# A change to a kernel

A Trainium2 kernel in Tile for eight cores. Each change is traced through the code before it is run; then its result is given, and at the end why.

## The reference

~~~python
import numpy as np
import jax
import jax.numpy as jnp
def _softmax(x, axis=-1):
    return jax.nn.softmax(x, axis=axis)
def _gelu(x):
    return jax.nn.gelu(x, approximate=True)
def _silu(x):
    return jax.nn.silu(x)
def _sigmoid(x):
    return jax.nn.sigmoid(x)
def _layernorm(x, axis=-1, eps=1e-05):
    m = jnp.mean(x, axis=axis, keepdims=True)
    v = jnp.var(x, axis=axis, keepdims=True)
    return (x - m) / jnp.sqrt(v + eps)
def _scatter_add(tgt, idx, src, axis=0):
    return tgt.at[idx].add(src)
def _segment_sum(src, seg, n):
    return jax.ops.segment_sum(src, seg, n)
kernel_name = 'mk_seq_preln_d1_jaxref_r8_c1e600'
def setup_float32(seed: int=0):
    np.random.seed(seed)
    _w = jnp.asarray
    def _L0_attn_setup():
        import jax, jax.numpy as jnp
        import numpy as np
        import math
        N_HEADS = 16
        def _rope_tables(seq_len, head_dim):
            pos = jnp.arange(seq_len, dtype=jnp.float32)
            freqs = jnp.exp(jnp.arange(0, head_dim, 2, dtype=jnp.float32) * (-math.log(10000.0) / head_dim))
            angles = pos[:, None] * freqs[None, :]
            cos_emb = jnp.zeros((seq_len, head_dim), jnp.float32).at[:, 0::2].set(jnp.cos(angles))
            sin_emb = jnp.zeros((seq_len, head_dim), jnp.float32).at[:, 1::2].set(jnp.sin(angles))
            return (cos_emb, sin_emb)
        key = jax.random.key(0)
        ks = jax.random.split(key, 5)
        B, S, D = (2, 256, 128)
        scale = 1.0 / math.sqrt(D)
        return {'x': jax.random.normal(ks[0], (B, S, D), jnp.float32), 'Wq': jax.random.normal(ks[1], (D, D), jnp.float32) * scale, 'Wk': jax.random.normal(ks[2], (D, D), jnp.float32) * scale, 'Wv': jax.random.normal(ks[3], (D, D), jnp.float32) * scale, 'Wo': jax.random.normal(ks[4], (D, D), jnp.float32) * scale}
    _L0_attn_in = _L0_attn_setup()
    def _L0_ffn_setup():
        import jax, jax.numpy as jnp
        import numpy as np
        B, S, H, F, E = (4, 256, 128, 512, 8)
        key = jax.random.key(0)
        ks = jax.random.split(key, 8)
        s = 1.0 / np.sqrt(H)
        sf = 1.0 / np.sqrt(F)
        return {'x': jax.random.normal(ks[0], (B, S, H), jnp.float32), 'wr': jax.random.uniform(ks[1], (H, E), jnp.float32, -s, s), 'br': jax.random.uniform(ks[2], (E,), jnp.float32, -s, s), 'w1': jax.random.uniform(ks[3], (E, H, F), jnp.float32, -s, s), 'b1': jax.random.uniform(ks[4], (E, F), jnp.float32, -s, s), 'w2': jax.random.uniform(ks[5], (E, F, H), jnp.float32, -sf, sf), 'b2': jax.random.uniform(ks[6], (E, H), jnp.float32, -sf, sf)}
    _L0_ffn_in = _L0_ffn_setup()
    _d = {'L0_attn_x': _L0_attn_in['x'], 'L0_attn_Wq': _L0_attn_in['Wq'], 'L0_attn_Wk': _L0_attn_in['Wk'], 'L0_attn_Wv': _L0_attn_in['Wv'], 'L0_attn_Wo': _L0_attn_in['Wo'], 'L0_ffn_wr': _L0_ffn_in['wr'], 'L0_ffn_br': _L0_ffn_in['br'], 'L0_ffn_w1': _L0_ffn_in['w1'], 'L0_ffn_b1': _L0_ffn_in['b1'], 'L0_ffn_w2': _L0_ffn_in['w2'], 'L0_ffn_b2': _L0_ffn_in['b2']}
    _x0 = _d['L0_attn_x']
    _d['L0_attn_x'] = jax.random.normal(jax.random.fold_in(jax.random.key(0), 1), (4, 1024, 128), dtype=_x0.dtype)
    del _x0
    return _d
def reference_float32(L0_attn_x, L0_attn_Wq, L0_attn_Wk, L0_attn_Wv, L0_attn_Wo, L0_ffn_wr, L0_ffn_br, L0_ffn_w1, L0_ffn_b1, L0_ffn_w2, L0_ffn_b2):
    def _L0_attn_ref(x, Wq, Wk, Wv, Wo):
        import jax, jax.numpy as jnp
        import numpy as np
        import math
        N_HEADS = 16
        def _rope_tables(seq_len, head_dim):
            pos = jnp.arange(seq_len, dtype=jnp.float32)
            freqs = jnp.exp(jnp.arange(0, head_dim, 2, dtype=jnp.float32) * (-math.log(10000.0) / head_dim))
            angles = pos[:, None] * freqs[None, :]
            cos_emb = jnp.zeros((seq_len, head_dim), jnp.float32).at[:, 0::2].set(jnp.cos(angles))
            sin_emb = jnp.zeros((seq_len, head_dim), jnp.float32).at[:, 1::2].set(jnp.sin(angles))
            return (cos_emb, sin_emb)
        B, S, D = x.shape
        H = N_HEADS
        hd = D // H
        q = (x @ Wq.T).reshape(B, S, H, hd)
        k = (x @ Wk.T).reshape(B, S, H, hd)
        v = (x @ Wv.T).reshape(B, S, H, hd)
        cos_emb, sin_emb = _rope_tables(S, hd)
        cos = cos_emb[None, :, None, :]
        sin = sin_emb[None, :, None, :]
        q = q * cos - jnp.roll(q, 1, axis=-1) * sin
        k = k * cos - jnp.roll(k, 1, axis=-1) * sin
        q = q.transpose(0, 2, 1, 3)
        k = k.transpose(0, 2, 1, 3)
        v = v.transpose(0, 2, 1, 3)
        scores = jnp.einsum('bhqd,bhkd->bhqk', q, k) / math.sqrt(hd)
        attn = jax.nn.softmax(scores, axis=-1)
        ctx = jnp.einsum('bhqk,bhkd->bhqd', attn, v)
        ctx = ctx.transpose(0, 2, 1, 3).reshape(B, S, D)
        return ctx @ Wo.T
    def _L0_ffn_ref(x, wr, br, w1, b1, w2, b2):
        import jax, jax.numpy as jnp
        import numpy as np
        B, S, H, F, E = (4, 256, 128, 512, 8)
        scores = jnp.einsum('bsh,he->bse', x, wr) + br
        expert_id = jnp.argmax(scores, axis=-1)
        h = jnp.einsum('bsh,ehf->ebsf', x, w1) + b1[:, None, None, :]
        h = jax.nn.gelu(h, approximate=False)
        y = jnp.einsum('ebsf,efh->ebsh', h, w2) + b2[:, None, None, :]
        one_hot = jax.nn.one_hot(expert_id, E, dtype=x.dtype)
        out = jnp.einsum('ebsh,bse->bsh', y, one_hot)
        return out
    x = L0_attn_x
    x = x + _L0_attn_ref(_layernorm(x, axis=-1), L0_attn_Wq, L0_attn_Wk, L0_attn_Wv, L0_attn_Wo)
    x = x + _L0_ffn_ref(_layernorm(x, axis=-1), L0_ffn_wr, L0_ffn_br, L0_ffn_w1, L0_ffn_b1, L0_ffn_w2, L0_ffn_b2)
    return x
_drawn_inputs = setup_float32
def setup_float32(seed=0):
    import zlib
    import numpy as np
    out = dict(_drawn_inputs(seed))
    spreads = {}
    factors = {'L0_ffn_b1': 3.119}
    for name, (base, spread) in spreads.items():
        noise = np.random.default_rng([zlib.crc32(name.encode()), seed]).standard_normal(out[name].shape)
        drawn = base * np.exp(spread * noise) if base else spread * noise
        out[name] = jnp.asarray(drawn.astype(out[name].dtype))
    for name, factor in factors.items():
        out[name] = (out[name] * factor).astype(out[name].dtype)
    return out
def setup_inputs():
    return {k: jnp.asarray(v).astype(jnp.bfloat16) for k, v in setup_float32(0).items()}
def reference(**inputs):
    out = reference_float32(**{k: v.astype(jnp.float32) for k, v in inputs.items()})
    return jax.tree.map(lambda v: v.astype(jnp.bfloat16), out)
~~~

## The kernel

This version passes the check below.

~~~python
import math
import ml_dtypes
import numpy as np
import concourse.bass as bass
from concourse import mybir
DT = mybir.dt
A = mybir.AluOpType
AF = mybir.ActivationFunctionType
AX = mybir.AxisListType.X
ENG = mybir.EngineType
BF, F32, F16 = DT.bfloat16, DT.float32, DT.float16
LIMIT = 60.0
WANT = 880
S, D, H, HD, E, F = 1024, 128, 16, 8, 8, 512
EPS = 1e-5
NT = 4
P = "L0_attn_"
G = "L0_ffn_"
def input_shard_spec():
    return {P + "x": (("core_a", "core_b"), None, None)}
def _tables():
    pos = np.arange(S, dtype=np.float64)
    fr = np.exp(np.arange(0, HD, 2, dtype=np.float64) * (-math.log(10000.0) / HD))
    ang = pos[:, None] * fr[None, :]
    t = np.zeros((2, 128, 512), np.float64)
    for half in range(2):
        for q in range(NT):
            tok = half * 512 + np.arange(128) * NT + q
            cols = q * 128 + np.arange(128)
            for j in range(4):
                for i in range(4):
                    t[half, 32 * j + 2 * i, cols] = np.cos(ang[tok, i])
                    t[half, 32 * j + 2 * i + 1, cols] = -np.sin(ang[tok, i])
                t[half, 32 * j + 8, cols] = 1.0
    sel = np.zeros((128, 512), np.float32)
    for h in range(H):
        g, j = divmod(h, 4)
        for r in range(8):
            sel[h * 8 + 2 * (r // 2), g * 128 + 32 * j + r] = 1.0
    ident = np.eye(128, dtype=np.float32)
    cb = np.concatenate([sel, ident], 1).astype(ml_dtypes.bfloat16)
    bcol = np.zeros((128, 1), np.float32)
    for j in range(4):
        bcol[32 * j + 8] = 1.0
    iota = np.tile(np.arange(8, dtype=np.float32)[None], (128, 1))
    cf = np.concatenate([bcol, iota], 1).astype(np.float32)
    return t.astype(np.float16), cb, cf
def kernel(tc, ins, outs):
    nc = tc.nc
    tab_np, cb_np, cf_np = _tables()
    tab_d = nc.inline_tensor(tab_np, name="rope_tab")
    cb_d = nc.inline_tensor(cb_np, name="const_bf")
    cf_d = nc.inline_tensor(cf_np, name="const_f32")
    x_d = ins[P + "x"]
    out = outs[0]
    V = nc.vector
    kp = tc.sbuf_pool(name="keep", bufs=1)
    wp = tc.sbuf_pool(name="work", bufs=2)
    ep = tc.sbuf_pool(name="pexp", bufs=5)
    ppv = tc.psum_pool(name="ppv", bufs=1)
    pms = tc.psum_pool(name="pms", bufs=1)
    with kp as kp, wp as wp, ep as ep, ppv as ppv, pms as pms:
        with tc.manual_schedule(engines={ENG.PE, ENG.Activation, ENG.DVE, ENG.SP}):
            _body(tc, nc, ins, out, x_d, tab_d, cb_d, cf_d, kp, wp, ep, ppv, pms)
def _body(tc, nc, ins, out, x_d, tab_d, cb_d, cf_d, kp, wp, ep, ppv, pms):
    V, T, ACT, PL = nc.vector, nc.tensor, nc.scalar, nc.gpsimd
    psc_cm = tc.psum_pool(name="psc", bufs=2)
    psc = psc_cm.__enter__()
    def view(ap, shape, dt):
        ap = ap[: shape[0], :]
        if dt == BF:
            ap = ap.bitcast(BF)
        ap = ap[:, : int(np.prod(shape[1:]))]
        if len(shape) == 3:
            ap = ap.rearrange("p (a b) -> p a b", b=shape[2])
        return ap
    def ms(shape, dt=F32):
        return view(pms.tile([128, 512], F32, name="ms")[:], shape, dt)
    half = nc.sync.partition_id() % 2
    hs = [half, 1 - half]
    xo = [kp.tile([128, 4, 128], BF, name=f"xo{s}") for s in range(2)]
    tab = [kp.tile([128, 512], F16, name=f"tab{s}") for s in range(2)]
    cb = kp.tile([128, 640], BF, name="cb")
    cf = kp.tile([128, 9], F32, name="cf")
    wq = kp.tile([128, 128], BF, name="wq")
    wk = kp.tile([128, 128], BF, name="wk")
    wv = kp.tile([128, 128], BF, name="wv")
    wo_ = kp.tile([128, 128], BF, name="wo_")
    w1 = kp.tile([128, E, F], BF, name="w1")
    w2 = [kp.tile([128, E, 128], BF, name=f"w2_{c}") for c in range(4)]
    wr = kp.tile([128, E], BF, name="wr")
    brb = kp.tile([128, E], BF, name="brb")
    b1 = kp.tile([E, F], BF, name="b1")
    b2 = kp.tile([E, 128], BF, name="b2")
    xr = x_d[0].rearrange("(h p q) d -> h p q d", h=2, q=NT)
    sel, ident = cb[:, 0:512], cb[:, 512:640]
    bcol, iota8 = cf[:, 0:1], cf[:, 1:9]
    ACT.dma_start(out=wq[:], in_=ins[P + "Wq"][:, :])
    ACT.dma_start(out=cb[:], in_=cb_d[:, :])
    SP = nc.sync
    SP.dma_start(out=xo[0][:], in_=xr[bass.ds(hs[0], 1)].squeeze(0))
    SP.dma_start(out=wk[:], in_=ins[P + "Wk"][:, :])
    SP.dma_start(out=xo[1][:], in_=xr[bass.ds(hs[1], 1)].squeeze(0))
    SP.dma_start(out=tab[0][:], in_=tab_d[bass.ds(hs[0], 1)].squeeze(0))
    SP.dma_start(out=cf[:], in_=cf_d[:, :])
    SP.dma_start(out=wv[:], in_=ins[P + "Wv"][:, :])
    SP.dma_start(out=tab[1][:], in_=tab_d[bass.ds(hs[1], 1)].squeeze(0))
    SP.dma_start(out=wo_[:], in_=ins[P + "Wo"][:, :])
    SP.dma_start(out=wr[:], in_=ins[G + "wr"][:, :])
    SP.dma_start(out=brb[:], in_=ins[G + "br"][:].unsqueeze(0).to_broadcast([128, E]))
    SP.dma_start(out=b1[:], in_=ins[G + "b1"][:, :])
    SP.dma_start(out=b2[:], in_=ins[G + "b2"][:, :])
    SP.dma_start(out=w1[:], in_=ins[G + "w1"][:, :, :].rearrange("e h f -> h e f"))
    w2r = ins[G + "w2"][:, :, :].rearrange("e (c f) h -> c f e h", c=4)
    for c in range(4):
        SP.dma_start(out=w2[c][:], in_=w2r[c])
    epsc = kp.tile([128, 1], F32, name="epsc")
    PL.memset(epsc[:], EPS)
    scr = kp.tile([128, 1], F32, name="scr")
    vsp = [kp.tile([128, 4, H, 9], BF, name=f"vsp{s}") for s in range(2)]
    PL.memset(vsp[0][:], 1.0)
    mhalf = kp.tile([128, 4], F32, name="mhalf")
    PL.memset(mhalf[:], -0.5)
    PL.memset(vsp[1][:], 1.0)
    xnT = [kp.tile([128, 4, 128], BF, name=f"xnT{s}") for s in range(2)]
    ksp = [[kp.tile([128, 512], BF, name=f"ksp{g}{s}") for s in range(2)] for g in range(4)]
    q00 = kp.tile([128, 128], BF, name="q00")
    q0r = kp.tile([128, 3, 128], BF, name="q0r")
    q0 = [q00[:]] + [q0r[:, g, :] for g in range(3)]
    qsp = [None] + [kp.tile([128, 4, 128], BF, name=f"qsp{b}") for b in range(1, 4)]
    wtq = kp.tile([128, 512], BF, name="wtq")
    wtk = kp.tile([128, 512], BF, name="wtk")
    wvT = kp.tile([128, 128], BF, name="wvT")
    woT = kp.tile([128, 128], BF, name="woT")
    identf = kp.tile([128, 128], F32, name="identf")
    cent = kp.tile([128, 128], BF, name="cent")
    wrc = kp.tile([128, E], F32, name="wrc")
    ACT.activation(scr[:], epsc[:], AF.Sqrt)
    zero = kp.tile([128, 512], BF, name="zero")
    V.memset(zero[:], 0.0)
    pz = ppv.tile([128, 512], F32, name="pv")
    for _ in range(6):
        T.matmul(pz[:], lhsT=zero[:, 0:128], rhs=zero[:], start=True, stop=True)
    pw = psc.tile([128, 3, 512], F32, name="sc")
    T.matmul(pw[:, 0, :], lhsT=wq[:], rhs=sel, start=True, stop=True)
    ACT.activation(wtq[:], pw[:, 0, :], AF.Copy)
    pj = psc.tile([128, 3, 512], F32, name="sc")
    T.matmul(pj[:, 0, :], lhsT=wk[:], rhs=sel, start=True, stop=True)
    pre = ppv.tile([128, 512], F32, name="pv")
    def spin0(n, cols):
        for _ in range(n):
            T.matmul(pre[:, 0:cols], lhsT=ident, rhs=sel[:, 0:cols], start=True, stop=True)
    spin0(4, 512)
    class LN:
        pass
    ln = []
    for s in range(2):
        o = LN()
        o.st = kp.tile([128, 4, 6], F32, name=f"st{s}")
        o.mv = kp.tile([128, 4, 2], F32, name=f"mv{s}")
        o.rs, o.ve = (kp.tile([128, 4], F32, name=f"{n}{s}") for n in ("rs", "ve"))
        o.xn = [kp.tile([128, 128], BF, name=f"xn{s}{q}") for q in range(4)]
        ln.append(o)
    def stats(s, q):
        V.bn_stats(ln[s].st[:, q, :], xo[s][:, q, :])
    def aggr(s, q):
        V.bn_aggr(ln[s].mv[:, q, :], ln[s].st[:, q, :])
    def norm(s, q):
        o = ln[s]
        V.tensor_scalar(o.xn[q][:], xo[s][:, q, :], o.mv[:, q, 0:1], o.rs[:, q : q + 1], A.subtract, A.mult)
    for q in range(4):
        stats(0, q)
        if q:
            aggr(0, q - 1)
    aggr(0, 3)
    ACT.activation(ln[0].ve[:], ln[0].mv[:, :, 1], AF.Sqrt, bias=epsc[:])
    stats(1, 0)
    V.reciprocal(ln[0].rs[:], ln[0].ve[:])
    nmr = kp.tile([128, 1], F32, name="nmr")
    V.scalar_tensor_tensor(nmr[:], ln[0].mv[:, 3, 0:1], -1.0, ln[0].rs[:, 3:4], A.mult, A.mult)
    ACT.activation(ln[0].xn[3][:], xo[0][:, 3, :], AF.Identity, scale=ln[0].rs[:, 3:4], bias=nmr[:])
    ACT.activation(wtk[:], pj[:, 0, :], AF.Copy)
    ACT.activation(scr[:], epsc[:], AF.Exp)
    pt = ms([128, 4, 128], BF)
    for q in range(3):
        norm(0, q)
    for q in range(4):
        T.transpose(pt[:, q, :], ln[0].xn[q][:], ident)
        spin0(1 if q < 3 else 5, 128)
    stats(1, 1)
    stats(1, 2)
    V.tensor_copy(xnT[0][:], pt)
    stats(1, 3)
    for q in range(3):
        aggr(1, q)
    def rstd1():
        aggr(1, 3)
        V.tensor_scalar(ln[1].ve[:], ln[1].mv[:, :, 1], EPS, None, A.add)
        PL.tensor_tensor(ln[1].rs[:], ln[1].ve[:], mhalf[:], A.pow)
    def kproj(g, s, dst):
        T.matmul(
            dst,
            lhsT=wtk[:, g * 128 : g * 128 + 128],
            rhs=xnT[s][:].rearrange("p q t -> p (q t)"),
            start=True,
            stop=True,
        )
        V.scalar_tensor_tensor(ksp[g][s][:], dst, bcol, tab[s][:], A.add, A.mult)
    def qmm(b, g, dst):
        T.matmul(dst, lhsT=wtq[:, g * 128 : g * 128 + 128], rhs=xnT[0][:, b, :], start=True, stop=True)
    def qblock(b):
        dst = ms([128, 4, 128])
        for g in range(4):
            qmm(b, g, dst[:, g, :])
        V.tensor_tensor(
            qsp[b][:], dst, tab[0][:, b * 128 : b * 128 + 128].unsqueeze(1).to_broadcast([128, 4, 128]), A.mult
        )
    def vproj(s):
        pp = ms([128, 4, 128])
        for q in range(4):
            T.matmul(pp[:, q, :], lhsT=xnT[s][:, q, :], rhs=wvT[:], start=True, stop=True)
        V.tensor_copy(vsp[s][:, :, :, 0:8], pp.rearrange("p q (h r) -> p q h r", r=8))
    def q0rope():
        V.tensor_tensor(
            q0r[:],
            pj[:, 2, 128:512].rearrange("p (g t) -> p g t", g=3),
            tab[0][:, 0:128].unsqueeze(1).to_broadcast([128, 3, 128]),
            A.mult,
        )
    def full_ppv():
        return ppv.tile([128, 512], F32, name="pv")
    qmm(0, 0, pj[:, 1, 0:128])
    V.tensor_tensor(q0[0], pj[:, 1, 0:128], tab[0][:, 0:128], A.mult)
    kproj(0, 0, pw[:, 0, :])
    for g in range(1, 4):
        qmm(0, g, pj[:, 2, g * 128 : g * 128 + 128])
    q0rope()
    kproj(1, 0, full_ppv()[:])
    rstd1()
    def wv_t():
        pp = full_ppv()[:, 0:128]
        T.matmul(pp, lhsT=wv[:], rhs=ident, start=True, stop=True)
        V.tensor_copy(wvT[:], pp)
    def norm1():
        wv_t()
        for q in range(4):
            norm(1, q)
    def start2():
        vproj(0)
        pt = view(full_ppv()[:], [128, 4, 128], BF)
        for q in range(4):
            T.transpose(pt[:, q, :], ln[1].xn[q][:], ident)
        V.tensor_copy(xnT[1][:], pt)
    def wo_t():
        pp = ms([128, 136])
        T.matmul(pp[:, 0:128], lhsT=wo_[:], rhs=ident, start=True, stop=True)
        T.matmul(pp[:, 128:136], lhsT=cent[:], rhs=wr[:], start=True, stop=True)
        V.tensor_copy(woT[:], pp[:, 0:128])
        V.tensor_copy(wrc[:], pp[:, 128:136])
    def qb(b):
        return lambda: qblock(b)
    def kp_(g, s):
        return lambda: kproj(g, s, ms([128, 512]))
    wtg = kp.tile([128, 2, 64], BF, name="wtg")
    def guard(s):
        if s == 0:
            for i, w in enumerate((wtq, wtk)):
                PL.tensor_copy(
                    wtg[:, i, :].rearrange("p (h r) -> p h r", r=4),
                    w[:].rearrange("p (h r) -> p h r", r=32)[:, :, 0:8:2],
                )
        dst = ms([128, 512])
        T.matmul(
            dst,
            lhsT=wtg[:].rearrange("p a b -> p (a b)"),
            rhs=xnT[s][:].rearrange("p q t -> p (q t)"),
            start=True,
            stop=True,
        )
        V.tensor_reduce(gmax[:, s : s + 1], dst, axis=AX, op=A.max, apply_absolute_value=True)
        if s == 1:
            V.tensor_tensor(gm[:], gmax[:, 0:1], gmax[:, 1:2], A.max)
    gm = kp.tile([128, 1], BF, name="gm")
    gr = kp.tile([1, 128], F32, name="gr")
    gp = kp.tile([1, 64], F32, name="gp")
    gq = kp.tile([1, 16, 2], F32, name="gq")
    gb = kp.tile([1, 16], F32, name="gb")
    g1 = kp.tile([1, 1], F32, name="g1")
    def flag():
        row = ms([1, 128])
        T.matmul(row, lhsT=gm[:], rhs=ident, start=True, stop=True)
        V.tensor_copy(gr[:], row)
        PL.tensor_tensor(gp[:], gr[:, 0:64], gr[:, 64:128], A.mult)
        gp4 = gp[:].rearrange("p (h r) -> p h r", r=4)
        PL.tensor_tensor(gq[:], gp4[:, :, 0:2], gp4[:, :, 2:4], A.add)
        PL.tensor_tensor(gb[:], gq[:, :, 0], gq[:, :, 1], A.add)
    def flag2():
        V.reduce_max(g1[:], gb[:], axis=AX)
        V.tensor_scalar(unsafe[:], g1[:], LIMIT * math.sqrt(HD), None, A.is_gt)
    def slow(nlast, bank):
        def qk(grp, pe):
            for u, unit in enumerate(grp):
                sc = bank()
                for a in range(4):
                    qk1(sc[:, a * 128 : a * 128 + 128], unit, a)
                ACT.activation(pe[:, u, :], sc, AF.Exp, scale=1.0 / math.sqrt(HD))
        nm = len(groups) - nlast
        V.memset(spread[:], 0.0)
        for b in range(4):
            for g in range(4):
                qa = q0[g] if b == 0 else qsp[b][:, g, :]
                for j in range(4):
                    r = slice(32 * j, 32 * j + 32)
                    mx = wp.tile([128, 2], F32, name="mx")
                    for m in range(2):
                        sc = bank()
                        T.matmul(sc, lhsT=qa[r, :], rhs=ksp[g][m][r, :], start=True, stop=True)
                        V.reduce_max(mx[:, m : m + 1], sc, axis=AX)
                    c = g * 128 + 32 * j + 8
                    V.tensor_tensor(spread[:, c : c + 1], mx[:, 0:1], mx[:, 1:2], A.max)
                    V.tensor_scalar(spread[:, c : c + 1], spread[:, c : c + 1], -1.0, None, A.mult)
                pm = ms([128, 128])
                T.matmul(pm, lhsT=spread[:, g * 128 : g * 128 + 128], rhs=ident, start=True, stop=True)
                V.tensor_tensor(qa, qa, pm, A.add)
        held_pv = pvt[3]
        for b in range(4):
            pvt[b] = held_pv
        seen = set()
        redo = [list(l) for l in f1_done]
        for i in range(nm):
            pe = pslow[i % 2]
            qk(groups[i], pe)
            for u, unit in enumerate(groups[i]):
                b = unit[0]
                pv(unit, pe, u, first=b not in seen)
                seen.add(b)
                if unit[1:] == (3, 1, 3):
                    normctx(b, 0, 16)
                    steps = chain_steps(b)
                    for fn in steps + redo[b]:
                        fn()
        for i in range(nm, len(groups)):
            qk(groups[i], pes[i])
    def consts():
        PL.tensor_copy(identf[:], ident)
        PL.tensor_scalar(cent[:], ident, -1.0 / 128, None, A.add)
    chain = [(8, kp_(3, 0), lambda: kproj(0, 1, full_ppv()[:])), (4, kp_(1, 1), None)]
    chain += [(4, None, f) for f in (lambda: vproj(1), kp_(2, 1), kp_(3, 1), qb(1))]
    chain += [(1, None, wo_t)] + [(4, None, f) for f in (qb(2), qb(3), lambda: guard(0), lambda: guard(1))]
    late = [flag, flag2]
    gmax = kp.tile([128, 2], F32, name="gmax")
    unsafe = kp.tile([1, 1], DT.int32, name="unsafe")
    spread = kp.tile([128, 512], BF, name="spread")
    pslow = [kp.tile([128, 3, 512], BF, name=f"pslow{i}") for i in range(2)]
    pvt = {}
    ctxq = [kp.tile([128, 128], BF, name=f"ctxq{b}") for b in range(4)]
    def qk1(dst, unit, a):
        b, g, m, j = unit
        r = slice(32 * j, 32 * j + 32)
        T.matmul(
            dst,
            lhsT=ksp[g][m][r, a * 128 : a * 128 + 128],
            rhs=q0[g][r, :] if b == 0 else qsp[b][r, g, :],
            start=True,
            stop=True,
        )
    def qk(grp, warm=0):
        sc = psc.tile([128, 3, 512], F32, name="sc")
        spin_to(sc[:, 2, :], warm)
        for a in range(4):
            for u, unit in enumerate(grp):
                qk1(sc[:, u, a * 128 : a * 128 + 128], unit, a)
        n = len(grp)
        pe = ep.tile([128, 3, 512], BF, name="pe")
        ACT.activation(pe[:, :n, :], sc[:, :n, :], AF.Exp, scale=1.0 / math.sqrt(HD))
        return pe
    def normctx(b, h0, h1):
        n = h1 - h0
        rc = wp.tile([128, n, 1], F32, name="rc")
        V.reciprocal(rc[:], pvt[b][0][:, h0:h1, 8:9])
        V.tensor_tensor(
            ctxq[b][:, h0 * 8 : h1 * 8].rearrange("p (j r) -> p j r", r=8),
            pvt[b][0][:, h0:h1, 0:8],
            rc[:].to_broadcast([128, n, 8]),
            A.mult,
        )
    def two_runs(full, c0):
        step = 144 - c0
        return full[:, c0 : c0 + 2 * step].rearrange("p (a c) -> p a c", a=2)[:, :, 0:9]
    def pv(unit, pe, u, first=None):
        b, g, m, j = unit
        h = 4 * g + j
        if first is None and b not in pvt:
            first = True
            full = ppv.tile([128, 512], F32, name="pv")
            pvt[b] = full[:, 0:144].rearrange("p (h r) -> p h r", r=9), full
        for a in range(4):
            T.matmul(
                two_runs(pvt[b][1], 9 * h),
                lhsT=pe[:, u, a * 128 : a * 128 + 128],
                rhs=vsp[m][:, a, h, :].unsqueeze(1).to_broadcast([128, 2, 9]),
                start=bool(first) and a == 0,
                stop=m == 1 and a == 3,
                skip_group_check=True,
            )
    x1s = [kp.tile([128, 128], F32, name=f"x1_{b}") for b in range(4)]
    ohs = [kp.tile([128, E], F32, name=f"oh_{b}") for b in range(4)]
    ohTs = [kp.tile([E, 128], BF, name=f"ohT_{b}") for b in range(4)]
    hst = [kp.tile([128, 4, 128], F32, name=f"hst_{b}") for b in range(3)]
    hT = [[kp.tile([128, 2, 128], BF, name=f"hT_{b}{c}") for c in range(2)] for b in range(4)]
    ob = [kp.tile([128, n, 128], BF, name=f"ob{i}") for i, n in enumerate((2, 1, 1))]
    env = {}
    def held(name, b, shape, dt):
        if (name, b) not in env:
            env[name, b] = kp.tile(shape, dt, name=f"{name}h_{b}")
        return env[name, b]
    def ctx_t(b, pt):
        T.matmul(pt, lhsT=ctxq[b][:], rhs=ident, start=True, stop=True)
        cT = held("cT", b, [128, 128], BF)
        V.tensor_copy(cT[:], pt)
        env["cT", b] = cT
    def wo(b, py):
        T.matmul(py, lhsT=env["cT", b][:], rhs=woT[:], start=True, stop=True)
        x1 = x1s[b]
        V.tensor_tensor(x1[:], py, xo[0][:, b, :], A.add)
        st2 = held("st2", b, [128, 6], F32)
        mv = held("mv", b, [128, 2], F32)
        V.bn_stats(st2[:], x1[:])
        V.bn_aggr(mv[:], st2[:])
        ve = held("ve", b, [128, 1], F32)
        V.tensor_scalar(ve[:], mv[:, 1:2], EPS, None, A.add)
        r2 = held("r2", b, [128, 1], F32)
        PL.tensor_tensor(r2[:], ve[:], mhalf[:, 0:1], A.pow)
        env["ln", b] = mv, r2
    def x_t(b, px):
        T.matmul(px, lhsT=x1s[b][:], rhs=identf[:], start=True, stop=True)
        xTf = held("xTf", b, [128, 128], F32)
        V.tensor_copy(xTf[:], px)
    def router(b, p2, pt=None, between=lambda: None):
        mv, r2 = env["ln", b]
        pr = p2[:, 0:E]
        if pt is None:
            pt = p2[:, 128:256]
        T.matmul(pr, lhsT=env["xTf", b][:], rhs=wrc[:], start=True, stop=True)
        lg = held("lg", b, [128, E], F32)
        m8 = held("m8", b, [128, 8], F32)
        i8 = held("i8", b, [128, 8], DT.uint32)
        oh = held("oh", b, [128, E], BF)
        xn2 = held("xn2", b, [128, 128], BF)
        V.tensor_scalar(xn2[:], x1s[b][:], mv[:, 0:1], r2[:], A.subtract, A.mult)
        between()
        T.matmul(pt, lhsT=xn2[:], rhs=ident, start=True, stop=True)
        V.scalar_tensor_tensor(lg[:], pr, r2[:], brb[:], A.mult, A.add)
        V.max(m8[:], lg[:])
        V.max_index(i8[:], m8[:], lg[:])
        V.tensor_scalar(oh[:], iota8, i8[:, 0:1], None, A.is_equal)
        PL.tensor_copy(ohs[b][:], oh[:])
        xT = held("xT", b, [128, 128], BF)
        V.tensor_copy(xT[:], pt)
    def oh_t(b, po):
        T.matmul(po, lhsT=env["oh", b][:], rhs=ident, start=True, stop=True)
        V.tensor_copy(ohTs[b][:], po)
    for b in range(4):
        env["xm", b] = [kp.tile([128, 4, 128], BF, name=f"xm{b}{i}") for i in range(2)]
    def xm_mul(b, i, mask):
        V.tensor_tensor(
            env["xm", b][i][:], mask, env["xT", b][:].unsqueeze(1).to_broadcast([128, 4, 128]), A.mult
        )
    def f1mm(b, fc, e, dst):
        if e < E:
            T.matmul(
                dst,
                lhsT=w1[:, e, fc * 128 : fc * 128 + 128],
                rhs=env["xm", b][e // 4][:, e % 4, :],
                start=e == 0,
                stop=False,
            )
        else:
            T.matmul(dst, lhsT=b1[:, fc * 128 : fc * 128 + 128], rhs=ohTs[b][:], start=False, stop=True)
    def masks(b, pm):
        oh = env["oh", b]
        for e in range(E):
            T.transpose(pm[:, e, :], oh[:, e : e + 1].to_broadcast([128, 128]), ident)
        for i in range(2):
            xm_mul(b, i, pm[:, 4 * i : 4 * i + 4, :])
    f1 = []
    f1_done = [[], [], []]
    def f1_push(b):
        def part(fc):
            def go():
                f1_done[b].append(go)
                ph = ms([128, 128])
                for e in range(9):
                    f1mm(b, fc, e, ph)
                V.tensor_copy(hst[b][:, fc, :], ph)
            return go
        f1.extend(part(fc) for fc in range(4))
    def spin(n):
        cur = pvt[max(pvt)][1] if pvt else None
        for _ in range(n):
            if cur is not None:
                T.matmul(
                    cur[:, 144:248], lhsT=ident, rhs=sel[:, 0:104], start=False, stop=False, skip_group_check=True
                )
    def chain_steps(b):
        return [
            lambda: ctx_t(b, ms([128, 128])),
            lambda: wo(b, ms([128, 128])),
            lambda: x_t(b, ms([128, 128])),
            lambda: router(b, ms([128, 256])),
            lambda: oh_t(b, ms([E, 128])),
            lambda: masks(b, ms([128, 8, 128], BF)),
        ]
    def ffn_chain(b):
        c, w, x, r, o, m = chain_steps(b)
        def end():
            f1_push(b)
        extra = late.pop(0) if late and b else None
        return [(1, extra, c), (1, None, w), (4, None, x), (2, None, r), (1, None, o), (8, m, end)]
    units = []
    for b in range(4):
        if b == 0:
            order = [(g, m) for m in range(2) for g in range(4)]
        else:
            order = [(g, m) for g in range(4) for m in range(2)]
        units += [(b, g, m, j) for g, m in order for j in range(4)]
    groups = [units[i : i + 3] for i in range(0, len(units), 3)]
    def turn():
        if chain:
            n, early, fn = chain.pop(0)
            return n * 128, early, fn
        if f1:
            return 9 * 128, None, f1.pop(0)
        return 0, None, None
    def spin_to(dst, n):
        for _ in range(n):
            T.matmul(dst, lhsT=ident, rhs=sel, start=True, stop=True)
    def fill():
        _, early, fn = turn()
        for f in (early, fn):
            if f:
                f()
    consts()
    pes = [qk(groups[0])]
    kproj(2, 0, ms([128, 512]))
    pes.append(qk(groups[1], 2))
    norm1()
    todo = []
    def step(i, side=True):
        nonlocal chain, todo
        grp = groups[i]
        if i + 2 < len(groups):
            pes.append(qk(groups[i + 2], 1 if i == 1 else 0))
        n, early, fn = turn() if side and i else (0, None, None)
        if early:
            early()
        todo += [(unit, pes[i], u) for u, unit in enumerate(grp)]
        done = None
        count = 0
        while todo and done is None and count < (0, 0, 3, 5)[min(i, 3)]:
            unit, pe, u = todo.pop(0)
            pv(unit, pe, u)
            count += 1
            if unit[1:] == (3, 1, 3):
                done = unit[0]
        if i == 0:
            start2()
        if i + 2 < len(groups):
            spin(-(-(WANT - n) // 104))
        if done is not None:
            normctx(done, 0, 16)
            if done < 3:
                chain += ffn_chain(done)
        if fn:
            fn()
    scope = locals()
    last = len(groups) - 2
    for i in range(last):
        step(i)
    while chain:
        fill()
    assert not todo
    psc_cm.__exit__(None, None, None)
    with tc.psum_pool(name="pt", bufs=3) as ptl, tc.psum_pool(name="pch", bufs=3) as pch:
        reg = nc.values_load(
            unsafe[0:1, 0:1], engines=[ENG.PE, ENG.Activation, ENG.DVE, ENG.Pool], min_val=0, max_val=1
        )
        def bank():
            return ptl.tile([128, 512], F32, name="t")[:]
        def rest():
            for i in range(last, len(groups)):
                step(i, False)
            _tail(tail_args)
        tail_args = dict(scope, bank=bank, ptl=ptl, pch=pch)
        saved = dict(env), list(chain), list(f1), [list(l) for l in f1_done], dict(pvt)
        with tc.If(reg != 0, preferred_fallthrough_block=False) as arm:
            slow(2, bank)
            rest()
        env.clear(); env.update(saved[0])
        chain[:] = saved[1]
        f1[:] = saved[2]
        for l, v in zip(f1_done, saved[3]):
            l[:] = v
        pvt.clear(); pvt.update(saved[4])
        todo = []
        with arm.Else():
            rest()
        _exchange(tail_args)
def _tail(L):
    class O:
        pass
    o = O()
    o.__dict__.update(L)
    tc, nc, V, T, ACT, PL, SP = o.tc, o.nc, o.V, o.T, o.ACT, o.PL, o.SP
    env, kp, wp, ptl, hT, hst, ohTs, ohs, x1s, ob, w2, b2, ident = (
        o.env, o.kp, o.wp, o.ptl, o.hT, o.hst, o.ohTs, o.ohs, o.x1s, o.ob, o.w2, o.b2, o.ident
    )
    ms = o.ms
    bank = o.bank
    def cbank(shape, dt=F32):
        return o.view(o.pch.tile([128, 512], F32, name="c")[:], shape, dt)
    def gelu(b, c2, src):
        ACT.activation(hT[b][c2][:], src, AF.Gelu)
    def gelus(b):
        for c2 in range(2):
            gelu(b, c2, hst[b][:, 2 * c2 : 2 * c2 + 2, :])
    def ffn1(b):
        for c2 in range(2):
            ph = cbank([128, 2, 128])
            for c in range(2):
                for e in range(9):
                    o.f1mm(b, 2 * c2 + c, e, ph[:, c, :])
                    if e in (2, 5, 8):
                        yield
            gelu(b, c2, ph)
    def select(b, lo, hi, pf):
        n = hi - lo
        pfv = pf.rearrange("p (e h) -> p e h", e=n)
        pr = kp.tile([128, n, 128], BF, name=f"pr{b}{lo}")
        if (b, lo) in ((2, 4), (3, 4), (3, 6)):
            V.tensor_tensor(pr[:], pfv, ohs[b][:, lo:hi].unsqueeze(2).to_broadcast([128, n, 128]), A.mult)
        else:
            for e in range(n):
                ACT.activation(pr[:, e, :], pfv[:, e, :], AF.Copy, scale=ohs[b][:, lo + e : lo + e + 1])
        env.setdefault(("prod", b), []).append(pr)
    def mm2(b):
        runs = ((0, 4), (4, 8)) if b < 3 else ((0, 4), (4, 6), (6, 8))
        for lo, hi in runs:
            pf = bank()[:, 0 : (hi - lo) * 128]
            for c in range(4):
                T.matmul(
                    pf,
                    lhsT=hT[b][c // 2][:, c % 2, :],
                    rhs=w2[c][:, lo:hi, :].rearrange("p e h -> p (e h)"),
                    start=c == 0,
                    stop=c == 3,
                )
                if c == 3:
                    select(b, lo, hi, pf)
                yield
    def pair(b):
        p0, p1 = env["prod", b]
        half = kp.tile([128, 2, 128], BF, name=f"half{b}")
        V.tensor_tensor(p0[:], p0[:], p1[:], A.add)
        V.tensor_tensor(half[:], p0[:, 0:2, :], p0[:, 2:4, :], A.add)
        env["prod", b] = [half]
    def acc2(b):
        po = cbank([128, 128])
        T.matmul(po, lhsT=ohTs[b][:], rhs=b2[:], start=True, stop=False)
        cols = [t[:, e, :] for t in env["prod", b] for e in range(t.shape[1])]
        for i, c in enumerate(cols):
            T.matmul(po, lhsT=ident, rhs=c, start=False, stop=i == len(cols) - 1)
        V.tensor_tensor(ob[max(b - 1, 0)][:, b if b < 2 else 0, :], po, x1s[b][:], A.add)
    def f1rest():
        if o.f1:
            o.f1.pop(0)()
    def take(w, n):
        for _ in range(n):
            next(w, None)
    gelus(0)
    gelus(1)
    m = [mm2(b) for b in range(4)]
    f1rest()
    o.ctx_t(3, cbank([128, 128]))
    f1rest()
    take(m[0], 2)
    o.wo(3, cbank([128, 128]))
    while o.f1:
        f1rest()
    gelus(2)
    take(m[0], 2)
    o.x_t(3, cbank([128, 128]))
    take(m[0], 3)
    o.router(3, cbank([128, 8]), cbank([128, 128]), lambda: take(m[0], 2))
    take(m[0], 2)
    take(m[1], 4)
    o.masks(3, ms([128, 8, 128], BF))
    o.oh_t(3, cbank([8, 128]))
    take(m[1], 9)
    pair(0)
    take(m[2], 2)
    acc2(0)
    take(m[2], 2)
    pair(1)
    take(m[2], 2)
    acc2(1)
    take(m[2], 3)
    f13 = ffn1(3)
    take(f13, 6)
    pair(2)
    acc2(2)
    take(f13, 8)
    take(m[3], 13)
    acc2(3)
def _exchange(L):
    tc, SP, out, kp, ob = (L[k] for k in ("tc", "SP", "out", "kp", "ob"))
    dst = out[:, :, :].flatten().rearrange("(r p q) -> p r q", r=8, p=128)
    for i, n in enumerate((2, 1, 1)):
        c0 = (0, 256, 384)[i]
        ev = kp.tile([128, 8, n * 128], BF, name=f"ev{i}")
        src = ob[i][:].rearrange("p t d -> p (t d)")
        with tc.collective(replica_groups=[list(range(8))], shared_outs=[ev[:]], sems=1) as cc:
            (recv,) = cc.sems
            inc = cc.remote_dma_broadcast_einops(ev[:], src, remote_sem=recv, repeat="R p f -> S p R f")
            cc.wait_inc(recv, inc if isinstance(inc, int) else 16, acquire=[ev[:]])
        SP.dma_start(out=dst[:, :, c0 : c0 + n * 128], in_=ev[:])
~~~

## The check

Each version is built for the chip and then run in the instruction-level simulator with its race detector on. The run must end, and the outputs must be finite and agree with the reference within bounds. A version can fail by a data race, a semaphore race, a deadlock, NaN or inf, wrong values, a read of memory that it has not written, or a refusal by the build. The simulator fills memory that was never written with NaN and refuses most reads of bytes that still belong to an earlier tile. Tile gives a tile its slot at its first write; tiles of one tag take their slots in the order in which the code first writes them, while other ready work may be reordered; a deadlock over slots is found when the kernel is built.

## Change 1, to the kernel above

~~~diff
--- before.py
+++ after.py
@@ -90,8 +90,9 @@
     w2 = [kp.tile([128, E, 128], BF, name=f"w2_{c}") for c in range(4)]
     wr = kp.tile([128, E], BF, name="wr")
     brb = kp.tile([128, E], BF, name="brb")
-    b1 = kp.tile([E, F], BF, name="b1")
-    b2 = kp.tile([E, 128], BF, name="b2")
+    b1 = kp.tile([128, F], BF, name="b1")
+    b2 = kp.tile([128, 128], BF, name="b2")
+    ohs_p = [kp.tile([128, 128], BF, name=f"oh{b}") for b in range(4)]
     xr = x_d[0].rearrange("(h p q) d -> h p q d", h=2, q=NT)
     sel, ident = cb[:, 0:512], cb[:, 512:640]
     bcol, iota8 = cf[:, 0:1], cf[:, 1:9]
@@ -108,8 +109,8 @@
     SP.dma_start(out=wo_[:], in_=ins[P + "Wo"][:, :])
     SP.dma_start(out=wr[:], in_=ins[G + "wr"][:, :])
     SP.dma_start(out=brb[:], in_=ins[G + "br"][:].unsqueeze(0).to_broadcast([128, E]))
-    SP.dma_start(out=b1[:], in_=ins[G + "b1"][:, :])
-    SP.dma_start(out=b2[:], in_=ins[G + "b2"][:, :])
+    SP.dma_start(out=b1[0:E, :], in_=ins[G + "b1"][:, :])
+    SP.dma_start(out=b2[0:E, :], in_=ins[G + "b2"][:, :])
     SP.dma_start(out=w1[:], in_=ins[G + "w1"][:, :, :].rearrange("e h f -> h e f"))
     w2r = ins[G + "w2"][:, :, :].rearrange("e (c f) h -> c f e h", c=4)
     for c in range(4):
@@ -122,6 +123,10 @@
     mhalf = kp.tile([128, 4], F32, name="mhalf")
     PL.memset(mhalf[:], -0.5)
     PL.memset(vsp[1][:], 1.0)
+    PL.memset(b1[:], 0.0)
+    PL.memset(b2[:], 0.0)
+    for t in ohs_p:
+        PL.memset(t[:], 0.0)
     xnT = [kp.tile([128, 4, 128], BF, name=f"xnT{s}") for s in range(2)]
     ksp = [[kp.tile([128, 512], BF, name=f"ksp{g}{s}") for s in range(2)] for g in range(4)]
     q00 = kp.tile([128, 128], BF, name="q00")
@@ -405,7 +410,7 @@
             )
     x1s = [kp.tile([128, 128], F32, name=f"x1_{b}") for b in range(4)]
     ohs = [kp.tile([128, E], F32, name=f"oh_{b}") for b in range(4)]
-    ohTs = [kp.tile([E, 128], BF, name=f"ohT_{b}") for b in range(4)]
+    ohTs = [kp.tile([128, 128], BF, name=f"ohT_{b}") for b in range(4)]
     hst = [kp.tile([128, 4, 128], F32, name=f"hst_{b}") for b in range(3)]
     hT = [[kp.tile([128, 2, 128], BF, name=f"hT_{b}{c}") for c in range(2)] for b in range(4)]
     ob = [kp.tile([128, n, 128], BF, name=f"ob{i}") for i, n in enumerate((2, 1, 1))]
@@ -445,7 +450,8 @@
         lg = held("lg", b, [128, E], F32)
         m8 = held("m8", b, [128, 8], F32)
         i8 = held("i8", b, [128, 8], DT.uint32)
-        oh = held("oh", b, [128, E], BF)
+        oh = ohs_p[b]
+        env["oh", b] = oh
         xn2 = held("xn2", b, [128, 128], BF)
         V.tensor_scalar(xn2[:], x1s[b][:], mv[:, 0:1], r2[:], A.subtract, A.mult)
         between()
@@ -453,8 +459,8 @@
         V.scalar_tensor_tensor(lg[:], pr, r2[:], brb[:], A.mult, A.add)
         V.max(m8[:], lg[:])
         V.max_index(i8[:], m8[:], lg[:])
-        V.tensor_scalar(oh[:], iota8, i8[:, 0:1], None, A.is_equal)
-        PL.tensor_copy(ohs[b][:], oh[:])
+        V.tensor_scalar(oh[:, 0:E], iota8, i8[:, 0:1], None, A.is_equal)
+        PL.tensor_copy(ohs[b][:], oh[:, 0:E])
         xT = held("xT", b, [128, 128], BF)
         V.tensor_copy(xT[:], pt)
     def oh_t(b, po):
@@ -508,7 +514,7 @@
             lambda: wo(b, ms([128, 128])),
             lambda: x_t(b, ms([128, 128])),
             lambda: router(b, ms([128, 256])),
-            lambda: oh_t(b, ms([E, 128])),
+            lambda: oh_t(b, ms([128, 128])),
             lambda: masks(b, ms([128, 8, 128], BF)),
         ]
     def ffn_chain(b):
@@ -695,7 +701,7 @@
     take(m[0], 2)
     take(m[1], 4)
     o.masks(3, ms([128, 8, 128], BF))
-    o.oh_t(3, cbank([8, 128]))
+    o.oh_t(3, cbank([128, 128]))
     take(m[1], 9)
     pair(0)
     take(m[2], 2)
~~~

### Trace

1. The diff, hunk by hunk.
 - Hunk 1: `b1` grows from `[E, F]` to `[128, F]` and `b2` from `[E, 128]` to `[128, 128]`. Four new tiles, `ohs_p`, are `[128, 128]` BF16 from `kp`, named `oh0`..`oh3`.
 - Hunk 2: the SP loads now write `b1[0:E, :]` and `b2[0:E, :]`.
 - Hunk 3: Pool memsets all of `b1`, `b2` and the four `ohs_p` tiles to 0.0, placed after `PL.memset(vsp[1][:], 1.0)`.
 - Hunk 4: `ohTs` become `[128, 128]`.
 - Hunks 5 and 6: the router takes `oh = ohs_p[b]`, registers it in `env["oh", b]`, writes `oh[:, 0:E]` and copies that slice to `ohs[b]`.
 - Hunks 7 and 8: the `oh_t` PSUM destinations become `[128, 128]`, in `ms` and in `cbank`.

2. Names and space. `kp` has `bufs=1`, so a repeated tag would share a slot. The new names `oh0`..`oh3` differ from `oh_0`..`oh_3` (`ohs`), and the old `ohh_b` tiles disappear. `b1` cost 1024 bytes per partition before and costs the same now, since the partition count does not change the bytes reserved per partition. `b2` and `ohTs` stay at 256 bytes. The growth is 4 × 256 = 1024 bytes, less the four small removed tiles. Among the large tenants are `w1` at 8 KiB, `w2` at 8 KiB, `ksp` at 8 KiB and `pe` at 5 × 3 KiB, far from the roughly 208 KiB usable, so space closes.

3. Shapes of the padded one-hot. `oh_t` multiplies `lhsT=env["oh", b][:]`, now 128×128, by `ident`, giving a 128×128 transpose in 512 bytes of one 2 KiB bank. `V.tensor_copy(ohTs[b][:], po)` has matching shapes. Rows 0..7 hold the one-hot. Rows 8..127 hold the transposed zero columns 8..127, which the memset of `ohs_p` wrote and which `V.tensor_scalar(oh[:, 0:E], ...)` leaves alone. Are those columns written before the first read? The Pool memset precedes the router in program order, and the `oh_t` matmul reads the whole tile, so it depends on both writers. No NaN arises there.

4. Other uses of `oh`. `masks` reads `oh[:, e : e + 1]` for e = 0..7, all inside 0:8. `PL.tensor_copy(ohs[b][:], oh[:, 0:E])` is 8 columns into 8, SBUF to SBUF, so Pool may do it. In the slow arm, the router rewrites columns 0:E of the same tile and the zero padding survives. `env["oh", b]` is set at each router call, so the `saved` restore cannot leave `masks` without it: for b = 3, both arms call `router(3, ...)` before `masks(3, ...)`.

5. Contractions. `f1mm` at e = 8 uses `lhsT=b1[:, fc * 128 : fc * 128 + 128]` and `rhs=ohTs[b][:]`, both now K = 128. `acc2` uses `lhsT=ohTs[b][:]`, `rhs=b2[:]`, also K = 128. For token t routed to expert e, the sum over 128 rows is `b1[e, f]` plus 120 terms of zero times zero, provided rows 0..7 of `b1` hold the biases.

6. Do rows 0..7 hold the biases? The printed order of writes to `b1` is:
 - first, `SP.dma_start(out=b1[0:E, :], in_=ins[G + "b1"][:, :])`;
 - then the `w1` load, the four `w2` loads, `epsc`, `scr`, `vsp[0]`, `mhalf` and `vsp[1]`;
 - then `PL.memset(b1[:], 0.0)`.
 The memset covers partitions 0..127, so it includes the 8 rows of the load. The same holds for `b2`: its load comes first, then `PL.memset(b2[:], 0.0)` over all of it.

7. Could the two run in the other order, or race? They overlap on partitions 0..7, a write after a write. Tile tracks such dependencies from the traced order, so the Pool memset waits for the DMA's completion and then writes. `manual_schedule` lists PE, Activation, DVE and SP; Pool is not in it, but reordering of ready work cannot pass a recorded dependency. So the zeros land last, on every schedule. There is no unordered access, hence no race.

8. Does that wait hang anything? Pool waits for two SP loads. Those loads wait on nothing from Pool: their sources are inputs and their tiles are fresh slots. Later Pool work, the `ohs_p` memsets, `consts()` and the `A.pow` for `rs`, is only delayed. The wait ends.

9. What the readers see. For each b, fc, the e = 8 matmul runs `f1mm` with `b1` all zero and adds 0 to the PSUM group; it still closes the group. For b = 0, fc = 0, b = 2, fc = 3, and b = 3 through `ffn1`, the result is alike: h lacks its bias. `acc2` for b = 0..3 starts the group with `ohTs` times zero, so `b2` is missing too. No later line reloads either tile.

10. Size of the error. `b1` is uniform in ±1/√128 = ±0.088 and scaled by 3.119, so ±0.276, standard deviation about 0.16. The pre-activation spread is about √128 × 0.051 ≈ 0.58, so the bias is a large part of h. After GELU with slope near 0.5, the error per hidden unit is about 0.08; through 512 weights of deviation about 0.0255 it becomes about 0.08 × 0.58 ≈ 0.05. The lost `b2` adds about 0.025. Outputs are of order 1, so the error is near 5 percent across every token, systematic and well above bf16 rounding. The numeric bound is not printed, so this step alone leaves some doubt about being caught.

11. Operand legality of the rest: memsets of BF16 SBUF by Pool are legal, the partial DMA destination starts at partition 0, and matmul operands start at partition 0 with matching K. The build has nothing new to refuse.

12. Weighing: the sole fault found is the zeroing of `b1` and `b2` after their loads, certain on every schedule and finite. No ordering, space or unwritten-read fault comes before it. The forecast is a run that ends with finite outputs lacking both FFN biases, failing the comparison.

Verdict before the run: it gives wrong values (chance of passing: 4 in 100).

### Result

The version gave wrong values.

~~~text
AssertionError: relative error 6.142109e-02 > 2e-2
assert 0.06142109070460296 < 0.02
~~~

## Trying a fix

Steps 6, 7 and 9 found this fault: `PL.memset(b1[:], 0.0)` and `PL.memset(b2[:], 0.0)` follow the loads into `[0:E, :]`, so both FFN biases are zero. That fits the finite relative error of 6.142109e-02 against 2e-2. The repair places both memsets before the loads and keeps the padding.

~~~diff
--- before.py
+++ after.py
@@ -110,4 +110,6 @@
     SP.dma_start(out=wr[:], in_=ins[G + "wr"][:, :])
     SP.dma_start(out=brb[:], in_=ins[G + "br"][:].unsqueeze(0).to_broadcast([128, E]))
+    PL.memset(b1[:], 0.0)
+    PL.memset(b2[:], 0.0)
     SP.dma_start(out=b1[0:E, :], in_=ins[G + "b1"][:, :])
     SP.dma_start(out=b2[0:E, :], in_=ins[G + "b2"][:, :])
@@ -124,6 +126,4 @@
     PL.memset(mhalf[:], -0.5)
     PL.memset(vsp[1][:], 1.0)
-    PL.memset(b1[:], 0.0)
-    PL.memset(b2[:], 0.0)
     for t in ohs_p:
         PL.memset(t[:], 0.0)
~~~

Each load now overwrites rows 0..7 after its memset, and rows 8..127 stay zero, so the 128-row contractions add the true biases. The new risk is that the SP queue waits for two Pool memsets before the `b1` and `b2` loads. Those memsets wait on nothing, so no cycle forms. Space and tile count do not change, and the padded one-hot is fully written before `oh_t` reads it. A hidden second fault is unlikely, and the run should pass. Chance of passing: 94 in 100.

The patched version passed the check.

The run confirms that the outputs stay within the bound once the zeros precede the loads; the patched version was not run on a chip. The patch cures the fault and keeps all of the padding. It gives up an overlap: on SP, the `b1` load now waits for a Pool memset, and the `b2`, `w1` and `w2` loads queue behind it. The code shows no other place to mend: the `ohs_p` memsets already precede the router's writes.

## Why change 1 failed

The deciding rule is program order in the code: Tile orders overlapping writes as they are traced, so of a partial load and a full-tile memset the one written later in the code decides the shared rows.

A chip would be harmed too (not run): the same ordering erases the biases there. In the original kernel no memset touched `b1` or `b2`; the loads were their only writers.

The trace in hindsight. The forecast was right, by the right cause. Step 6 decided it by listing the writes to `b1` and `b2` in order; step 7 showed that the zeros land last rather than race.

Recounted: 0.0884 × 3.119 is 0.276, deviation 0.16; √128 × 0.051 is 0.58; √512 × 0.0255 is 0.58; 0.08 × 0.58 is 0.046, and with 0.0255 for `b2`, combined as root of squares, about 0.053 in all. The measured 0.0614 is close.

Step 10 rested on an estimate and on a bound that was not printed; the message gives 2e-2 and settles it. The pass of the patched version supports steps 2 to 5 on padding, names and shapes, in the simulator.

To carry over. When a tile is padded to more partitions and zero-filled, list every write to it in code order: a full-tile memset traced after a partial load erases the load without any race.
